# Softmax-maxima split moved from the Pool and Scalar engines to the Vector engine, with a deeper first-pass lead, earlier max transposes, interleaved q/k splitting and chunked gate/up weight loads

A Trainium2 kernel in raw Bass, reviewed for correctness before it was run.

## The reference

~~~python
import numpy as np
import jax
import jax.numpy as jnp
def _softmax(x, axis=-1):
    return jax.nn.softmax(x, axis=axis)
def _gelu(x):
    return jax.nn.gelu(x, approximate=True)
def _silu(x):
    return jax.nn.silu(x)
def _sigmoid(x):
    return jax.nn.sigmoid(x)
def _layernorm(x, axis=-1, eps=1e-05):
    m = jnp.mean(x, axis=axis, keepdims=True)
    v = jnp.var(x, axis=axis, keepdims=True)
    return (x - m) / jnp.sqrt(v + eps)
def _scatter_add(tgt, idx, src, axis=0):
    return tgt.at[idx].add(src)
def _segment_sum(src, seg, n):
    return jax.ops.segment_sum(src, seg, n)
kernel_name = 'mk_seq_postln_d1_jaxref_r8_b17c87'
def setup_inputs(seed: int=0):
    np.random.seed(seed)
    _w = jnp.asarray
    def _L0_attn_setup():
        import jax, jax.numpy as jnp
        import numpy as np
        B, N, D = (8, 128, 512)
        H = 8
        HEAD_DIM = D // H
        E = HEAD_DIM // H
        key = jax.random.key(seed)
        ks = jax.random.split(key, 7)
        s = 0.02
        return {'x': jax.random.normal(ks[0], (B, N, D), dtype=jnp.float32), 'Wqk_w': jax.random.normal(ks[1], (2 * HEAD_DIM, D), dtype=jnp.float32) * s, 'Wqk_b': jnp.zeros((2 * HEAD_DIM,), dtype=jnp.float32), 'Wv_w': jax.random.normal(ks[2], (HEAD_DIM, D), dtype=jnp.float32) * s, 'Wv_b': jnp.zeros((HEAD_DIM,), dtype=jnp.float32), 'Wo_w': jax.random.normal(ks[3], (D, HEAD_DIM), dtype=jnp.float32) * s, 'Wo_b': jnp.zeros((D,), dtype=jnp.float32)}
    _L0_attn_in = _L0_attn_setup()
    def _L0_ffn_setup():
        import jax, jax.numpy as jnp
        import numpy as np
        H = 512
        I = 1792
        G = 128
        def dequant(q, s, g=G):
            O, In = q.shape
            return (q.reshape(O, In // g, g).astype(s.dtype) * s[:, :, None]).reshape(O, In)
        key = jax.random.key(seed)
        ks = jax.random.split(key, 7)
        x = jax.random.normal(ks[0], (2, 256, H), dtype=jnp.float32)
        def mk_qlinear(kq, ksc, out_d, in_d):
            q = jax.random.randint(kq, (out_d, in_d), -8, 8, dtype=jnp.int32)
            s = jax.random.uniform(ksc, (out_d, in_d // G), dtype=jnp.float32, minval=0.005, maxval=0.02)
            return (q, s)
        gate_q, gate_s = mk_qlinear(ks[1], ks[2], I, H)
        up_q, up_s = mk_qlinear(ks[3], ks[4], I, H)
        down_q, down_s = mk_qlinear(ks[5], ks[6], H, I)
        return {'x': x, 'gate_q': gate_q, 'gate_s': gate_s, 'up_q': up_q, 'up_s': up_s, 'down_q': down_q, 'down_s': down_s}
    _L0_ffn_in = _L0_ffn_setup()
    _d = {'L0_attn_x': _L0_attn_in['x'], 'L0_attn_Wqk_w': _L0_attn_in['Wqk_w'], 'L0_attn_Wqk_b': _L0_attn_in['Wqk_b'], 'L0_attn_Wv_w': _L0_attn_in['Wv_w'], 'L0_attn_Wv_b': _L0_attn_in['Wv_b'], 'L0_attn_Wo_w': _L0_attn_in['Wo_w'], 'L0_attn_Wo_b': _L0_attn_in['Wo_b'], 'L0_ffn_gate_q': _L0_ffn_in['gate_q'], 'L0_ffn_gate_s': _L0_ffn_in['gate_s'], 'L0_ffn_up_q': _L0_ffn_in['up_q'], 'L0_ffn_up_s': _L0_ffn_in['up_s'], 'L0_ffn_down_q': _L0_ffn_in['down_q'], 'L0_ffn_down_s': _L0_ffn_in['down_s']}
    _x0 = _d['L0_attn_x']
    _d['L0_attn_x'] = jax.random.normal(jax.random.fold_in(jax.random.key(seed), 1), (2, 1024, 512), dtype=_x0.dtype)
    del _x0
    return _d
def reference(L0_attn_x, L0_attn_Wqk_w, L0_attn_Wqk_b, L0_attn_Wv_w, L0_attn_Wv_b, L0_attn_Wo_w, L0_attn_Wo_b, L0_ffn_gate_q, L0_ffn_gate_s, L0_ffn_up_q, L0_ffn_up_s, L0_ffn_down_q, L0_ffn_down_s):
    def _L0_attn_ref(x, Wqk_w, Wqk_b, Wv_w, Wv_b, Wo_w, Wo_b):
        import jax, jax.numpy as jnp
        import numpy as np
        B, N, D = (8, 128, 512)
        H = 8
        HEAD_DIM = D // H
        E = HEAD_DIM // H
        b, n, _ = x.shape
        qk = (x @ Wqk_w.T + Wqk_b).reshape(b, n, H, E, 2)
        q = jnp.transpose(qk[..., 0], (0, 2, 1, 3))
        k = jnp.transpose(qk[..., 1], (0, 2, 1, 3))
        v = (x @ Wv_w.T + Wv_b).reshape(b, n, H, E)
        v = jnp.transpose(v, (0, 2, 1, 3))
        scores = jnp.einsum('bhqd,bhkd->bhqk', q, k)
        attn = jax.nn.softmax(scores, axis=-1) / jnp.asarray(HEAD_DIM ** 0.5, x.dtype)
        out = jnp.einsum('bhsl,bhlv->bhsv', attn, v)
        out = jnp.transpose(out, (0, 2, 1, 3)).reshape(b, n, H * E)
        return out @ Wo_w.T + Wo_b
    def _L0_ffn_ref(x, gate_q, gate_s, up_q, up_s, down_q, down_s):
        import jax, jax.numpy as jnp
        import numpy as np
        H = 512
        I = 1792
        G = 128
        def dequant(q, s, g=G):
            O, In = q.shape
            return (q.reshape(O, In // g, g).astype(s.dtype) * s[:, :, None]).reshape(O, In)
        Wg = dequant(gate_q, gate_s)
        Wu = dequant(up_q, up_s)
        Wd = dequant(down_q, down_s)
        gate_score = jax.nn.silu(jnp.einsum('bsh,ih->bsi', x, Wg))
        intermediate = gate_score * jnp.einsum('bsh,ih->bsi', x, Wu)
        return jnp.einsum('bsi,hi->bsh', intermediate, Wd)
    x = L0_attn_x
    x = _layernorm(x + _L0_attn_ref(x, L0_attn_Wqk_w, L0_attn_Wqk_b, L0_attn_Wv_w, L0_attn_Wv_b, L0_attn_Wo_w, L0_attn_Wo_b), axis=-1)
    x = _layernorm(x + _L0_ffn_ref(x, L0_ffn_gate_q, L0_ffn_gate_s, L0_ffn_up_q, L0_ffn_up_s, L0_ffn_down_q, L0_ffn_down_s), axis=-1)
    return x
_drawn_inputs = setup_inputs
def setup_inputs(seed=0):
    import zlib
    import numpy as np
    out = dict(_drawn_inputs(seed))
    spreads = {'L0_attn_Wqk_b': (0.0, 0.8), 'L0_attn_Wv_b': (0.0, 0.8), 'L0_attn_Wo_b': (0.0, 0.1)}
    factors = {'L0_attn_Wqk_w': 8.0, 'L0_attn_Wv_w': 8.0, 'L0_attn_Wo_w': 8.0}
    for name, (base, spread) in spreads.items():
        noise = np.random.default_rng([zlib.crc32(name.encode()), seed]).standard_normal(out[name].shape)
        drawn = base * np.exp(spread * noise) if base else spread * noise
        out[name] = jnp.asarray(drawn.astype(out[name].dtype))
    for name, factor in factors.items():
        out[name] = (out[name] * factor).astype(out[name].dtype)
    return out
~~~

## The kernel before

This version passed the check below.

~~~python
from contextlib import ExitStack
import numpy as np
import concourse.bass as bass
from concourse import mybir
ALU = mybir.AluOpType
ACT = mybir.ActivationFunctionType
F32 = mybir.dt.float32
F16 = mybir.dt.float16
BF16 = mybir.dt.bfloat16
I32 = mybir.dt.int32
AX = mybir.AxisListType
P = 128
B, N, D = 2, 1024, 512
T = B * N
H, E = 8, 8
HD = H * E
I = 1792
C = D // P
G = I // P
TB = 512
NB = T // TB
BT = TB // P
KT = N // P
SLOTS = 12
KR = SLOTS * E
MROW = 9 * E
VC = 32
HG = 4
NG = H // HG
STEPS = NG * KT
ALL = NB * STEPS
FG = HG * BT * 2
FIRST = NB * NG * FG
AHEAD = FG + 8
TILES = NB * G
LAG = 6
NM = LAG + 2
EPS = 1e-5
WSCALE = 1024.0
MINUS_ONES = float(np.array([0xBF80BF80], np.uint32).view(np.float32)[0])
def build(nc, x, xT, wqkT, bqk, wvT, bv, woT, gq, gs, uq, us, dq, ds, out):
    ctx = ExitStack()
    with ctx:
        def sb(name, shape, dt):
            return ctx.enter_context(nc.sbuf_tensor(name, shape, dt))
        def sem(name):
            return ctx.enter_context(nc.semaphore(name))
        stack = [sb(f"stack{b}", [P, 2, H * N], BF16) for b in range(B)]
        ks = [stack[b][0:KR, 0, :].rearrange("p (h n) -> p h n", h=H) for b in range(B)]
        qs = [stack[b][0:KR, 1, :].rearrange("p (k h n) -> p k h n", k=N // TB, h=H) for b in range(B)]
        wd = stack[0][:, :, 0:G * D].bitcast(F16).rearrange("p s (g n) -> p s g n", g=G)
        mparts = stack[1][:, 0, 0:2 * NM * TB].bitcast(F16).rearrange("p (s k n) -> p s k n", s=2, k=NM)
        yt = stack[1][:, 1, 0:2 * BT * TB].bitcast(F32).rearrange("p (t n) -> p t n", t=BT)
        arena = sb("arena", [P, NB, C * TB], F32)
        xt = [arena[:, k, :].rearrange("p (c n) -> p c n", c=C) for k in range(2)]
        vst = [arena[:, 2 + b, :].rearrange("p (k h v) -> p k h v", k=KT, h=H) for b in range(B)]
        x1t = [arena[:, k, :].bitcast(F16).rearrange("p (s c n) -> p s c n", s=2, c=C) for k in range(NB)]
        x1 = sb("x1", [P, T // P, D], F32)
        qkf = x1[:, 8:10, :].rearrange("p a n -> p (a n)")
        res1 = x1[:, 10:12, :].rearrange("p a n -> p (a n)")
        part = [x1[:, 12 + i, :].bitcast(BF16) for i in range(3)]
        vtmp = x1[:, 15, :]
        wg = sb("wg", [P, C, I], F16)
        wu = sb("wu", [P, C, I], F16)
        pbuf = sb("pbuf", [P, 4, 2 * TB], F32)
        tmp = pbuf[:, :, :].rearrange("p a (b n) -> p (a b) n", b=2)
        ag, au, sg = [tmp[:, 0 + k, :] for k in range(2)], [tmp[:, 2 + k, :] for k in range(2)], \
            [tmp[:, 4 + k, :] for k in range(2)]
        dqs = sb("dqs", [P, 2, D], F16)
        dsb = sb("dsb", [P, 2, D], F32)
        w32 = sb("w32", [P, D], F32)
        sdr = sb("sdr", [G, D], F32)
        sds = sb("sds", [G, D], F32)
        wqk_s = sb("wqk_s", [P, C, 2 * HD], F32)
        wv_s = sb("wv_s", [P, C, HD], F32)
        wo_s = sb("wo_s", [KR, D], F32)
        bqk_s = sb("bqk_s", [P, 1], F32)
        bv_s = sb("bv_s", [P, 1], F32)
        gs_s = sb("gs_s", [P, G, C], F32)
        us_s = sb("us_s", [P, G, C], F32)
        ident = sb("ident", [P, P], F32)
        eps = sb("eps", [P, 1], F32)
        avt = sb("avt", [P, 2, TB], F32)
        att = sb("att", [P, BT, KR], F32)
        attT = sb("attT", [KR, TB], F32)
        rec = sb("rec", [P, BT, HG], F32)
        mxh = sb("mxh", [P, 2, HG * BT, 2], F32)
        mx = sb("mx", [P, 2, HG * BT], F32)
        maxt = sb("maxt", [HG * BT, 2, P], F32)
        mres = sb("mres", [HG * BT, 2, P], F32)
        mp = sb("mp", [HG * BT, 2, 3, P], BF16)
        st = sb("st", [P, BT, 6], F32)
        mv = sb("mv", [P, BT, 2], F32)
        sd = sb("sd", [P, BT], F32)
        rstd = sb("rstd", [P, BT], F32)
        ps = ctx.enter_context(nc.psum_tensor("ps", [P, 8, TB], F32))
        bank = [ps[:, k, :] for k in range(8)]
        MAXB, AVB, MISC, GUB = 4, 6, 7, 4
        ds_scaled = nc.dram_tensor("ds_scaled", [G, D], F32, kind="Internal").ap()
        s_xt = [[sem(f"xt_loaded{k}_{c}") for c in range(C)] for k in range(2)]
        s_wqk = sem("qk_weights_loaded")
        s_wv = sem("v_weights_loaded")
        s_wo = sem("out_weights_loaded")
        s_x = [sem(f"x_loaded{b}") for b in range(B)]
        s_gu = sem("gate_up_loaded")
        s_sc = sem("gate_up_scales_loaded")
        s_sdr = sem("down_scales_loaded")
        s_sds = sem("down_scales_multiplied")
        s_sdd = sem("down_scales_stored")
        s_dq = [sem(f"down_q_loaded{k}") for k in range(2)]
        s_dsb = [sem(f"down_scales_spread{k}") for k in range(2)]
        s_id = sem("identity_ready")
        s_fill = sem("stack_rows_filled")
        s_zero = sem("v_zeroed")
        s_const = sem("constants_set")
        s_proj = sem("projection_full")
        s_projr = sem("projection_read")
        s_vt = sem("v_transposed")
        s_vc = sem("v_placed")
        s_split = sem("qk_residual_ready")
        s_parts = sem("qk_parts_ready")
        s_stk = [sem(f"k_and_q_block0_stacked{b}") for b in range(B)]
        s_stq = [sem(f"q_block1_stacked{b}") for b in range(B)]
        s_mxf = sem("max_scores_full")
        s_mxr = sem("max_scores_read")
        s_mxc = sem("maxima_combined")
        s_msp = sem("maxima_split")
        s_mrow = sem("max_parts_ready")
        s_mld = [sem(f"max_rows_in_stack{g}") for g in range(NG)]
        s_scf = sem("scores_full")
        s_exp = sem("exp_done")
        s_av = sem("av_step_done")
        s_ave = sem("av_evacuated")
        s_mf = sem("misc_full")
        s_mr = sem("misc_read")
        s_rec = sem("denominators_inverted")
        s_bn = sem("ln_stats_of_tile")
        s_st = sem("ln_mean_variance_ready")
        s_sd = sem("ln_deviation_ready")
        s_rstd = sem("ln_inverse_ready")
        s_x1 = sem("x1_ready")
        s_hi = sem("x1t_high_ready")
        s_w32 = sem("down_weights_dequantised")
        s_wh = sem("down_weights_high_ready")
        s_wl = sem("down_weights_low_ready")
        s_guf = sem("gate_up_full")
        s_a0 = sem("first_group_scaled")
        s_gud = sem("group_added")
        s_silu = sem("silu_done")
        s_mul = sem("inner_ready")
        s_mh = sem("inner_high_ready")
        s_ml = sem("inner_low_ready")
        s_dn = sem("down_tile_done")
        s_dnl = sem("down_last_bank_done")
        s_ye = sem("down_evacuated")
        s_y = sem("down_added")
        s_res = sem("result_ready")
        s_out = sem("output_stored")
        block = ctx.enter_context(nc.Block())
        def misc_at(n):
            uses = []
            if n < ALL and (n + 2) % KT == 0:
                uses.append(("M", (n + 2) // KT, 0))
            f, r = divmod(n - 9, KT)
            if r == 0 and 0 <= f and n < ALL:
                uses.append(("avT", f, 0))
            u, r = divmod(n - STEPS, STEPS)
            if 0 <= u < NB - 1:
                if r == 2:
                    uses.append(("attT", u, 0))
                if 4 <= r < 4 + BT:
                    uses.append(("wo", u, r - 4))
                if 11 <= r < 11 + C:
                    uses.append(("x1T", u, r - 11))
            return [use for use in uses if use[0] != "M" or use[1] < NB * NG]
        tail = [("avT", NB * NG - 1, 0), ("attT", NB - 1, 0)] + [("wo", NB - 1, k) for k in range(BT)] \
            + [None, None] + [("x1T", NB - 1, c) for c in range(C)]
        def tail_at(t, half):
            i = 2 * t + half
            return [tail[i]] if i < len(tail) and tail[i] else []
        misc_order = [("M", 0, 0)] + [use for n in range(ALL) for use in misc_at(n)] + [use for use in tail if use]
        def misc_bank(*use):
            return bank[0] if use in tail else bank[MISC]
        def misc_count(*use):
            return misc_order.index(use) + 1
        @block.sync
        def _(sp):
            def load_xt(b):
                for k in range(2):
                    if b == 0 and k == 0:
                        sp.dma_start(wqk_s[:], wqkT).then_inc(s_wqk, 16)
                    for c in range(C):
                        q0 = (2 * b + k) * TB
                        sp.dma_start(xt[k][:, c, :], xT[c, :, q0:q0 + TB]).then_inc(s_xt[k][c], 16)
                    if b == 0 and k == 0:
                        sp.dma_start(bqk_s[:], bqk).then_inc(s_wqk, 16)
            def to_slots(b, i, block):
                for j in range(3):
                    if block == 0:
                        r = 3 * j + i
                        sp.dma_start(ks[b][r * E:(r + 1) * E, :, :], part[i][HD:2 * HD, :]).then_inc(s_stk[b], 16)
                    r = 3 * i + j
                    sp.dma_start(qs[b][r * E:(r + 1) * E, block, :, :],
                                 part[i][0:HD, block * TB:(block + 1) * TB]).then_inc((s_stk, s_stq)[block][b], 16)
            def stacks(b):
                sp.wait_ge(s_fill, 4)
                for i in range(3):
                    sp.wait_ge(s_parts, 3 * b + i + 1)
                    to_slots(b, i, 0)
            load_xt(0)
            sp.dma_start(wv_s[:], wvT).then_inc(s_wv, 16)
            sp.dma_start(bv_s[:], bv).then_inc(s_wv, 16)
            stacks(0)
            sp.wait_ge(s_proj, 3)
            load_xt(1)
            for i in range(3):
                to_slots(0, i, 1)
            sp.dma_start(wo_s[:], woT).then_inc(s_wo, 16)
            def max_rows(f):
                u, g = divmod(f, NG)
                sp.wait_ge(s_mrow, f + 1)
                sp.wait_ge(s_mxf, (f + 1) * FG)
                b, k = divmod(u, N // TB)
                for i in range(3):
                    dst = qs[b][MROW + i:MROW + i + 1, k, g * HG:(g + 1) * HG, :]
                    sp.dma_start(dst, mp[:, f % 2, i, :]).then_inc(s_mld[g], 16)
            max_rows(0)
            stacks(1)
            for i in range(3):
                to_slots(1, i, 1)
            sp.dma_start(x1[:, 0:8, :], x[0:8].rearrange("t p n -> p t n")).then_inc(s_x[0], 16)
            sp.dma_start(gs_s[:], gs).then_inc(s_sc, 16)
            sp.dma_start(us_s[:], us).then_inc(s_sc, 16)
            sp.dma_start(sdr[:], ds).then_inc(s_sdr, 16)
            max_rows(1)
            sp.wait_ge(s_stk[1], 16 * 18)
            sp.wait_ge(s_stq[1], 16 * 9)
            sp.wait_ge(s_vt, B)
            sp.dma_start(x1[:, 8:16, :], x[8:16].rearrange("t p n -> p t n")).then_inc(s_x[1], 16)
            for f in range(2, NB * NG):
                max_rows(f)
            for blk in range(NB - 1):
                sp.wait_ge(s_res, BT * (blk + 1))
                sp.dma_start(out[blk * BT:(blk + 1) * BT].rearrange("t p n -> p t n"),
                             x1[:, blk * BT:(blk + 1) * BT, :]).then_inc(s_out, 16)
            for t in range(T // P - BT, T // P):
                sp.wait_ge(s_res, t + 1)
                sp.dma_start(out[t], x1[:, t, :]).then_inc(s_out, 16)
            sp.wait_ge(s_out, 16 * (NB - 1 + BT))
        @block.gpsimd
        def _(pool):
            nc.gpsimd.memset(ident[:], 0.0).then_inc(s_id, 1)
            pool.wait_ge(s_id, 1)
            nc.gpsimd.affine_select(out=ident[:], in_=ident[:], compare_op=ALU.not_equal, fill=1.0, base=0,
                                    pattern=[[-1, P]], channel_multiplier=1).then_inc(s_id, 1)
            pool.wait_ge(s_id, 2)
            for b in range(B):
                for k, value in enumerate((MINUS_ONES, 0.0)):
                    if 2 * b + k:
                        pool.wait_ge(s_fill, 2 * b + k)
                    nc.gpsimd.memset(stack[b][64:96, k, :].bitcast(F32), value).then_inc(s_fill, 1)
            def split_max(f):
                pool.wait_ge(s_mr, misc_count("M", f, 0))
                if f >= 2:
                    pool.wait_ge(s_mld[f % NG], 16 * 3 * (f // NG))
                nc.gpsimd.tensor_copy(mp[:, f % 2, 0, :], maxt[:, f % 2, :]).then_inc(s_msp, 1)
                pool.wait_ge(s_msp, 4 * f + 1)
                nc.gpsimd.tensor_tensor(mres[:, 0, :], maxt[:, f % 2, :], mp[:, f % 2, 0, :], ALU.subtract)\
                  .then_inc(s_msp, 1)
                pool.wait_ge(s_msp, 4 * f + 2)
                nc.gpsimd.tensor_copy(mp[:, f % 2, 1, :], mres[:, 0, :]).then_inc(s_msp, 1)
                pool.wait_ge(s_msp, 4 * f + 3)
                nc.gpsimd.tensor_tensor(mres[:, 1, :], mres[:, 0, :], mp[:, f % 2, 1, :], ALU.subtract)\
                  .then_inc(s_msp, 1)
                pool.wait_ge(s_msp, 4 * f + 4)
                nc.gpsimd.tensor_copy(mp[:, f % 2, 2, :], mres[:, 1, :]).then_inc(s_mrow, 1)
            def load_down(g):
                if g >= 2:
                    pool.wait_ge(s_w32, g - 1)
                pool.dma_start(dqs[:, g % 2, :], dq[g]).then_inc(s_dq[g % 2], 16)
                pool.dma_start(dsb[:, g % 2, :], ds_scaled[g:g + 1, :].to_broadcast([P, D])).then_inc(s_dsb[g % 2], 16)
            def down_weights(g):
                if g + 1 < G:
                    load_down(g + 1)
                pool.wait_ge(s_dq[g % 2], 16 * (g // 2 + 1))
                pool.wait_ge(s_dsb[g % 2], 16 * (g // 2 + 1))
                if g:
                    pool.wait_ge(s_wl, g)
                nc.gpsimd.tensor_tensor(w32[:], dqs[:, g % 2, :], dsb[:, g % 2, :], ALU.mult).then_inc(s_w32, 1)
                if g == 0:
                    pool.wait_ge(s_scf, 2 * ALL // B)
                pool.wait_ge(s_w32, g + 1)
                nc.gpsimd.tensor_copy(wd[:, 0, g, :], w32[:]).then_inc(s_wh, 1)
                pool.wait_ge(s_wh, g + 1)
                nc.gpsimd.tensor_tensor(wd[:, 1, g, :], w32[:], wd[:, 0, g, :], ALU.subtract).then_inc(s_wl, 1)
                pool.wait_ge(s_wl, g + 1)
            pool.wait_ge(s_fill, 4)
            split_max(0)
            pool.dma_start(wg[:], gq.rearrange("c p n -> p c n")).then_inc(s_gu, 16)
            split_max(1)
            pool.dma_start(wu[:], uq.rearrange("c p n -> p c n")).then_inc(s_gu, 16)
            pool.wait_ge(s_sds, 1)
            pool.dma_start(ds_scaled, sds[:]).then_inc(s_sdd, 16)
            pool.wait_ge(s_sdd, 16)
            load_down(0)
            for f in range(2, NB * NG):
                pool.wait_ge(s_mrow, f)
                split_max(f)
                pool.wait_ge(s_mrow, f + 1)
                if f >= 4:
                    for g in range(5 * (f - 4), min(5 * (f - 3), G)):
                        down_weights(g)
            def inner_low(t):
                pool.wait_ge(s_mh, t + 1)
                if t:
                    pool.wait_ge(s_ml, t)
                if t >= NM:
                    pool.wait_ge(s_dn, t - NM + 1)
                nc.gpsimd.tensor_tensor(mparts[:, 1, t % NM, :], sg[t % 2], mparts[:, 0, t % NM, :],
                                        ALU.subtract).then_inc(s_ml, 1)
            for t in range(TILES):
                inner_low(t)
                blk, i = divmod(t, G)
                if blk and LAG - 1 <= i < LAG - 1 + BT:
                    k = i - LAG + 1
                    n = BT * (blk - 1) + k
                    pool.wait_ge(s_ml, t + 1)
                    pool.wait_ge(s_ye, n + 1)
                    nc.gpsimd.tensor_tensor(x1[:, n, :], yt[:, k, :], x1[:, n, :], ALU.add).then_inc(s_y, 1)
                    pool.wait_ge(s_y, n + 1)
        @block.scalar
        def _(act):
            def project(b):
                for k in range(2):
                    act.wait_ge(s_proj, 3 * b + k + 1)
                    if b and k == 0:
                        act.wait_ge(s_parts, 3 * b)
                    nc.scalar.activation(qkf[:, k * TB:(k + 1) * TB], bank[k], ACT.Identity, bias=bqk_s[:])\
                      .then_inc(s_projr, 1)
                act.wait_ge(s_proj, 3 * b + 3)
                if b:
                    act.wait_ge(s_vt, b)
                nc.scalar.activation(vtmp, bank[2], ACT.Identity, bias=bv_s[:]).then_inc(s_projr, 1)
            def exps(n):
                for pair in range(2):
                    pi = 2 * n + pair
                    act.wait_ge(s_scf, pi + 1)
                    if n >= 2:
                        act.wait_ge(s_av, n - 1)
                    nc.scalar.activation(pbuf[:, pi % 4, :].rearrange("p (a n) -> p a n", a=2),
                                         ps[:, 2 * (pi % 2):2 * (pi % 2) + 2, :], ACT.Exp).then_inc(s_exp, 1)
            def av_out(f):
                act.wait_ge(s_av, (f + 1) * KT)
                if f >= 2:
                    act.wait_ge(s_mf, misc_count("avT", f - 2, 0))
                nc.scalar.activation(avt[:, f % 2, :], bank[AVB], ACT.Copy).then_inc(s_ave, 1)
            def att_out(u):
                act.wait_ge(s_mf, misc_count("attT", u, 0))
                nc.scalar.activation(attT[:], misc_bank("attT", u, 0)[0:KR, :], ACT.Copy).then_inc(s_mr, 1)
            def max_out(f):
                act.wait_ge(s_mf, misc_count("M", f, 0))
                if f >= 2:
                    act.wait_ge(s_mrow, f - 1)
                nc.scalar.activation(maxt[:, f % 2, :], bank[MISC][0:HG * BT, 0:P], ACT.Copy).then_inc(s_mr, 1)
            def deviation(n):
                act.wait_ge(s_st, n + 1)
                if n:
                    act.wait_ge(s_rstd, n)
                nc.scalar.activation(sd[:], mv[:, :, 1], ACT.Sqrt, bias=eps[:]).then_inc(s_sd, 1)
            def x1_high(u, c):
                act.wait_ge(s_mf, misc_count("x1T", u, c))
                if u == 2:
                    act.wait_ge(s_av, 2 * STEPS)
                nc.scalar.activation(x1t[u][:, 0, c, :], misc_bank("x1T", u, c), ACT.Copy).then_inc(s_hi, 1)
            def misc_out(kind, u, k):
                if kind == "M":
                    max_out(u)
                if kind == "attT":
                    att_out(u)
                if kind == "x1T":
                    x1_high(u, k)
            act.wait_ge(s_wqk, 32)
            act.wait_ge(s_wv, 32)
            act.wait_ge(s_const, 1)
            project(0)
            project(1)
            max_out(0)
            for n in range(ALL):
                exps(n)
                if n and n % KT == 0:
                    av_out(n // KT - 1)
                for use in misc_at(n):
                    misc_out(*use)
                if n > STEPS and n % STEPS == 9:
                    deviation(n // STEPS - 1)
            av_out(NB * NG - 1)
            def silu(t):
                act.wait_ge(s_gud, 6 * t + 5)
                if t >= 2:
                    act.wait_ge(s_ml, t - 1)
                nc.scalar.activation(sg[t % 2], ag[t % 2], ACT.Silu).then_inc(s_silu, 1)
            def inner_high(t):
                act.wait_ge(s_mul, t + 1)
                if t >= NM:
                    act.wait_ge(s_dn, t - NM + 1)
                nc.scalar.activation(mparts[:, 0, t % NM, :], sg[t % 2], ACT.Copy).then_inc(s_mh, 1)
            def down_out(k, blk):
                act.wait_ge(s_dn, G * (blk + 1))
                if blk:
                    act.wait_ge(s_y, BT * (blk - 1) + k + 1)
                nc.scalar.activation(yt[:, k, :], bank[k], ACT.Copy, scale=1.0 / WSCALE).then_inc(s_ye, 1)
            act.wait_ge(s_sc, 32)
            act.wait_ge(s_av, ALL)
            for t in range(TILES + 2):
                blk, i = divmod(t, G)
                if t < TILES:
                    for n, (dst, scl, freed) in enumerate(((ag, gs_s, s_silu), (au, us_s, s_mul))):
                        act.wait_ge(s_guf, 8 * t + n + 1)
                        if t >= 2:
                            act.wait_ge(freed, t - 1)
                        nc.scalar.activation(dst[t % 2], bank[GUB + n], ACT.Copy, scale=scl[:, i, 0:1])\
                          .then_inc(s_a0, 1)
                for use in tail_at(t, 0):
                    misc_out(*use)
                if t < TILES and blk and i == LAG:
                    for k in range(BT):
                        down_out(k, blk - 1)
                if t >= 2:
                    inner_high(t - 2)
                if 1 <= t <= TILES:
                    silu(t - 1)
                for use in tail_at(t, 1):
                    misc_out(*use)
                if t == 3:
                    deviation(NB - 1)
                if t < TILES and blk and i == G - 1:
                    deviation(NB + blk - 1)
            deviation(2 * NB - 1)
        @block.tensor
        def _(pe):
            def projections(b):
                def qk(k, c):
                    pe.wait_ge(s_xt[k][c], 16 * (b + 1))
                    if b and c == 0:
                        pe.wait_ge(s_projr, 3 * b)
                    mm = nc.tensor.matmul(bank[k], wqk_s[:, c, :], xt[k][:, c, :], start=(c == 0), stop=(c == C - 1))
                    if c == C - 1:
                        mm.then_inc(s_proj, 1)
                def v(c):
                    for k in range(2):
                        mm = nc.tensor.matmul(bank[2][k * HD:(k + 1) * HD, :], wv_s[:, c, :], xt[k][:, c, :],
                                              start=(c == 0), stop=(c == C - 1))
                    if c == C - 1:
                        mm.then_inc(s_proj, 1)
                def vt():
                    pe.wait_ge(s_projr, 3 * (b + 1))
                    if b:
                        pe.wait_ge(s_vc, 2 * b)
                    else:
                        pe.wait_ge(s_id, 2)
                    for t in range(BT):
                        mm = nc.tensor.transpose(bank[3][:, t * P:(t + 1) * P], vtmp[:, t * P:(t + 1) * P], ident[:])
                    mm.then_inc(s_vt, 1)
                return [(qk, k, c) for k in range(2) for c in range(C)] + [(v, c) for c in range(C)] + [(vt,)]
            def first_pass(n):
                u, r = divmod(n, H * BT * 2)
                h, r = divmod(r, BT * 2)
                qt, half = divmod(r, 2)
                b, k = divmod(u, N // TB)
                if n % (4 * FG) == 0:
                    pe.wait_ge(s_stk[b], 16 * 18)
                elif n % (2 * FG) == 0:
                    pe.wait_ge(s_stq[b], 16 * 9)
                if n >= 2:
                    pe.wait_ge(s_mxr, n - 1)
                nc.tensor.matmul(bank[MAXB + n % 2], qs[b][:, k, h, qt * P:(qt + 1) * P],
                                 ks[b][:, h, half * TB:(half + 1) * TB], start=True, stop=True).then_inc(s_mxf, 1)
            def misc(kind, u, k):
                if misc_count(kind, u, k) > 1:
                    pe.wait_ge(s_mr, misc_count(kind, u, k) - 1)
                if (kind, u, k) == tail[0]:
                    pe.wait_ge(s_exp, 2 * ALL)
                dst = misc_bank(kind, u, k)
                if kind == "M":
                    pe.wait_ge(s_mxc, u + 1)
                    mm = nc.tensor.transpose(dst[0:HG * BT, 0:P], mx[:, u % 2, :], ident[:])
                elif kind == "avT":
                    pe.wait_ge(s_ave, u + 1)
                    for t in range(BT):
                        mm = nc.tensor.transpose(dst[:, t * P:(t + 1) * P], avt[:, u % 2, t * P:(t + 1) * P], ident[:])
                elif kind == "attT":
                    for t in range(BT):
                        mm = nc.tensor.transpose(dst[0:KR, t * P:(t + 1) * P], att[:, t, :], ident[:])
                elif kind == "wo":
                    if k == 0:
                        pe.wait_ge(s_wo, 16)
                    mm = nc.tensor.matmul(dst, attT[:, k * P:(k + 1) * P], wo_s[:], start=True, stop=True)
                else:
                    pe.wait_ge(s_x1, u + 1)
                    for t in range(BT):
                        mm = nc.tensor.transpose(dst[:, t * P:(t + 1) * P], x1[:, u * BT + t, k * P:(k + 1) * P],
                                                 ident[:])
                mm.then_inc(s_mf, 1)
            def scores(n, pair):
                u, s = divmod(n, STEPS)
                g, kt = divmod(s, KT)
                b, k = divmod(u, N // TB)
                pi = 2 * n + pair
                if kt == 0 and pair == 0:
                    pe.wait_ge(s_mld[g], 16 * 3 * (u + 1))
                if pi >= 2:
                    pe.wait_ge(s_exp, pi - 1)
                elif pi == 0:
                    pe.wait_ge(s_vc, 2 * B)
                for j in range(2):
                    h = g * HG + 2 * pair + j
                    mm = nc.tensor.matmul(bank[2 * (pi % 2) + j], ks[b][:, h, kt * P:(kt + 1) * P],
                                          qs[b][:, k, h, :], start=True, stop=True)
                mm.then_inc(s_scf, 1)
            def av(n):
                u, s = divmod(n, STEPS)
                g, kt = divmod(s, KT)
                b = u * TB // N
                pe.wait_ge(s_exp, 2 * n + 2)
                if n == 0:
                    pe.wait_ge(s_vc, 2 * B)
                if kt == 0 and n:
                    pe.wait_ge(s_ave, n // KT)
                for j in range(HG):
                    mm = nc.tensor.matmul(bank[AVB][j * VC:(j + 1) * VC, :], vst[b][:, kt, g * HG + j, :],
                                          pbuf[:, (2 * n + j // 2) % 4, (j % 2) * TB:(j % 2 + 1) * TB],
                                          start=(kt == 0), stop=(kt == KT - 1))
                mm.then_inc(s_av, 1)
            def piece(p):
                p[0](*p[1:])
            pe.wait_ge(s_wqk, 32)
            for n, p in enumerate(projections(0)):
                if n == 2 * C:
                    pe.wait_ge(s_wv, 32)
                piece(p)
            later = projections(1)
            for n in range(AHEAD):
                first_pass(n)
                if n >= 8 and n % 2 and later:
                    piece(later.pop(0))
                if n == FG + 2:
                    misc("M", 0, 0)
            for n in range(ALL):
                ahead = [AHEAD + 4 * n + j for j in range(4) if AHEAD + 4 * n + j < FIRST]
                for pair in range(2):
                    scores(n, pair)
                    for m in ahead[pair:pair + 1]:
                        first_pass(m)
                if n:
                    av(n - 1)
                for m in ahead[2:]:
                    first_pass(m)
                for use in misc_at(n):
                    misc(*use)
            av(ALL - 1)
            def down(t):
                blk, i = divmod(t, G)
                pe.wait_ge(s_ml, t + 1)
                if t == 0:
                    pe.wait_ge(s_wl, G)
                    pe.wait_ge(s_mr, len(misc_order))
                if i == 0 and blk:
                    pe.wait_ge(s_ye, BT * blk)
                for k in range(BT):
                    for n, (a, w) in enumerate(((0, 0), (0, 1), (1, 0))):
                        mm = nc.tensor.matmul(bank[k], mparts[:, a, t % NM, k * P:(k + 1) * P], wd[:, w, i, :],
                                              start=(i == 0 and n == 0), stop=(i == G - 1 and n == 2))
                    if t == TILES - 1:
                        mm.then_inc(s_dnl, 1)
                if t < TILES - 1:
                    mm.then_inc(s_dn, 1)
            pe.wait_ge(s_gu, 32)
            pe.wait_ge(s_mxr, FIRST)
            pe.wait_ge(s_mr, len(misc_order) - len([use for use in tail if use]))
            for t in range(TILES + LAG):
                blk, i = divmod(t, G)
                if t < TILES:
                    for j in range(8):
                        c, n = divmod(j, 2)
                        w = (wg, wu)[n]
                        if j < 4:
                            if t:
                                pe.wait_ge(s_gud, 6 * (t - 1) + j + 3)
                            elif j == AVB - GUB:
                                pe.wait_ge(s_ave, NB * NG)
                        elif j < 6:
                            pe.wait_ge(s_a0, 2 * t + j - 3)
                        else:
                            pe.wait_ge(s_gud, 6 * t + j - 5)
                        for a in range(2):
                            mm = nc.tensor.matmul(bank[GUB + j % 4], w[:, c, i * P:(i + 1) * P], x1t[blk][:, a, c, :],
                                                  start=(a == 0), stop=(a == 1))
                        mm.then_inc(s_guf, 1)
                        if j in (2, 6):
                            for use in tail_at(t, j // 4):
                                misc(*use)
                if t >= LAG:
                    down(t - LAG)
        @block.vector
        def _(dve):
            nc.vector.memset(eps[:], EPS).then_inc(s_const, 1)
            nc.vector.memset(att[:], 0.0).then_inc(s_zero, 1)
            nc.vector.memset(arena[:, 2:4, :], 0.0).then_inc(s_zero, 1)
            dve.wait_ge(s_zero, 2)
            nc.vector.memset(att[:, :, HD:HD + 1], 1.0)
            for b in range(B):
                nc.vector.memset(vst[b][:, :, :, E:E + 1], float(HD) ** 0.5)
            def split(b):
                dve.wait_ge(s_projr, 3 * b + 2)
                if b:
                    dve.wait_ge(s_stk[b - 1], 16 * 18)
                    dve.wait_ge(s_stq[b - 1], 16 * 9)
                nc.vector.tensor_copy(part[0], qkf).then_inc(s_parts, 1)
                dve.wait_ge(s_parts, 3 * b + 1)
                nc.vector.tensor_tensor(res1, qkf, part[0], ALU.subtract).then_inc(s_split, 1)
                dve.wait_ge(s_split, b + 1)
                nc.vector.tensor_copy(part[1], res1).then_inc(s_parts, 1)
                dve.wait_ge(s_parts, 3 * b + 2)
                nc.vector.tensor_tensor(part[2], res1, part[1], ALU.subtract).then_inc(s_parts, 1)
            def place_v(b):
                dve.wait_ge(s_vt, b + 1)
                for k in range(2):
                    src = bank[3].rearrange("p (t k h e) -> p t k h e", t=BT, k=2, h=H)[:, :, k, :, :]
                    nc.vector.tensor_copy(vst[b][:, k * BT:(k + 1) * BT, :, 0:E], src).then_inc(s_vc, 1)
            def reduce(n):
                f, r = divmod(n, HG * BT * 2)
                qh, half = divmod(r, 2)
                dve.wait_ge(s_mxf, n + 1)
                nc.vector.tensor_reduce(mxh[:, f % 2, qh, half:half + 1], bank[MAXB + n % 2], AX.X, ALU.max)\
                  .then_inc(s_mxr, 1)
            def combine(f):
                dve.wait_ge(s_mxr, (f + 1) * HG * BT * 2)
                if f >= 2:
                    dve.wait_ge(s_mf, misc_count("M", f - 2, 0))
                nc.vector.tensor_tensor(mx[:, f % 2, :], mxh[:, f % 2, :, 0], mxh[:, f % 2, :, 1], ALU.max)\
                  .then_inc(s_mxc, 1)
            def normalise(f):
                dve.wait_ge(s_mf, misc_count("avT", f, 0))
                g = f % NG
                src = misc_bank("avT", f, 0).rearrange("p (t h v) -> p t h v", t=BT, h=HG)
                nc.vector.reciprocal(rec[:], src[:, :, :, E]).then_inc(s_rec, 1)
                dve.wait_ge(s_rec, f + 1)
                dst = att[:, :, g * HG * E:(g + 1) * HG * E].rearrange("p t (h e) -> p t h e", h=HG)
                nc.vector.tensor_tensor(dst, src[:, :, :, 0:E], rec[:].unsqueeze(3).to_broadcast([P, BT, HG, E]),
                                        ALU.mult).then_inc(s_mr, 1)
            def add_attention(u, t):
                dve.wait_ge(s_mf, misc_count("wo", u, t))
                if t == 0:
                    dve.wait_ge(s_x[u * TB // N], 16)
                x1_t = x1[:, u * BT + t, :]
                nc.vector.tensor_tensor(x1_t, misc_bank("wo", u, t), x1_t, ALU.add).then_inc(s_mr, 1)
                dve.wait_ge(s_mr, misc_count("wo", u, t))
                nc.vector.bn_stats(st[:, t, :], x1_t).then_inc(s_bn, 1)
            def mean_variance(n):
                dve.wait_ge(s_bn, BT * (n + 1))
                for t in range(BT):
                    op = nc.vector.bn_aggr(mv[:, t, :], st[:, t, :])
                op.then_inc(s_st, 1)
            def apply(n, done):
                blk = n % NB
                dve.wait_ge(s_sd, n + 1)
                nc.vector.reciprocal(rstd[:], sd[:]).then_inc(s_rstd, 1)
                dve.wait_ge(s_rstd, n + 1)
                for t in range(BT):
                    x1_t = x1[:, blk * BT + t, :]
                    op = nc.vector.tensor_scalar(x1_t, x1_t, mv[:, t, 0:1], rstd[:, t:t + 1], ALU.subtract, ALU.mult)
                    if done is s_res:
                        op.then_inc(s_res, 1)
                if done is not s_res:
                    op.then_inc(done, 1)
            def x1_low(u, c):
                dve.wait_ge(s_hi, u * C + c + 1)
                nc.vector.tensor_tensor(x1t[u][:, 1, c, :], misc_bank("x1T", u, c), x1t[u][:, 0, c, :], ALU.subtract)\
                  .then_inc(s_mr, 1)
            split(0)
            place_v(0)
            def misc_read(kind, u, k):
                if kind == "avT":
                    normalise(u)
                if kind == "wo":
                    add_attention(u, k)
                if kind == "x1T":
                    x1_low(u, k)
            def maxima(n):
                reduce(n)
                if (n + 1) % FG == 0:
                    combine(n // FG)
            for n in range(AHEAD):
                maxima(n)
                if n == 28:
                    split(1)
                if n == AHEAD - 2:
                    place_v(1)
            for n in range(ALL):
                for j in range(4):
                    if AHEAD + 4 * n + j < FIRST:
                        maxima(AHEAD + 4 * n + j)
                if n == 4:
                    dve.wait_ge(s_sdr, 16)
                    nc.vector.tensor_scalar(sds[:], sdr[:], WSCALE, None, ALU.mult).then_inc(s_sds, 1)
                for use in misc_at(n):
                    misc_read(*use)
                if n > STEPS and n % STEPS == 8:
                    mean_variance(n // STEPS - 1)
                if n > STEPS and n % STEPS == 10:
                    apply(n // STEPS - 1, s_x1)
            def product(t):
                dve.wait_ge(s_silu, t + 1)
                dve.wait_ge(s_gud, 6 * t + 6)
                nc.vector.tensor_tensor(sg[t % 2], sg[t % 2], au[t % 2], ALU.mult).then_inc(s_mul, 1)
            def stats(blk, t):
                dve.wait_ge(s_y, BT * blk + t + 1)
                nc.vector.bn_stats(st[:, t, :], x1[:, blk * BT + t, :]).then_inc(s_bn, 1)
            for t in range(TILES + 1):
                blk, i = divmod(t, G)
                if t < TILES:
                    for j in range(2, 8):
                        c, n = divmod(j, 2)
                        acc, scl = ((ag, gs_s), (au, us_s))[n]
                        dve.wait_ge(s_guf, 8 * t + j + 1)
                        if c == 1:
                            dve.wait_ge(s_a0, 2 * t + n + 1)
                        else:
                            dve.wait_ge(s_gud, 6 * t + j - 3)
                        nc.vector.scalar_tensor_tensor(out=acc[t % 2], in0=bank[GUB + j % 4], scalar=scl[:, i, c:c + 1],
                                                       in1=acc[t % 2], op0=ALU.mult, op1=ALU.add).then_inc(s_gud, 1)
                        if j in (3, 7):
                            for use in tail_at(t, j // 4):
                                misc_read(*use)
                if 1 <= t <= TILES:
                    product(t - 1)
                if t == 2:
                    mean_variance(NB - 1)
                if t == 3:
                    apply(NB - 1, s_x1)
                if t < TILES and blk and LAG + 3 <= i < LAG + 3 + BT:
                    stats(blk - 1, i - LAG - 3)
                if t < TILES and blk and i == LAG + 2 + BT:
                    mean_variance(NB + blk - 1)
                if blk >= 2 and i == 0:
                    apply(NB + blk - 2, s_res)
            for k in range(BT):
                n = (NB - 1) * BT + k
                dve.wait_ge(s_dnl, k + 1)
                nc.vector.scalar_tensor_tensor(out=x1[:, n, :], in0=bank[k], scalar=1.0 / WSCALE, in1=x1[:, n, :],
                                               op0=ALU.mult, op1=ALU.add).then_inc(s_y, 1)
                stats(NB - 1, k)
            mean_variance(2 * NB - 1)
            apply(2 * NB - 1, s_res)
def kernel(L0_attn_x, L0_attn_Wqk_w, L0_attn_Wqk_b, L0_attn_Wv_w, L0_attn_Wv_b, L0_attn_Wo_w, L0_attn_Wo_b,
           L0_ffn_gate_q, L0_ffn_gate_s, L0_ffn_up_q, L0_ffn_up_s, L0_ffn_down_q, L0_ffn_down_s):
    import concourse.bacc as bacc
    from concourse.bass_utils import run_bass_kernel_spmd
    x = np.asarray(L0_attn_x).reshape(T, D)
    wqk, bqk = np.asarray(L0_attn_Wqk_w), np.asarray(L0_attn_Wqk_b)
    wqk = wqk.reshape(H, E, 2, D).transpose(2, 1, 0, 3).reshape(2 * HD, D)
    bqk = bqk.reshape(H, E, 2).transpose(2, 1, 0).reshape(2 * HD, 1)
    bv = np.asarray(L0_attn_Wv_b)
    wo = np.zeros((KR, D), np.float32)
    wo[0:HD] = np.asarray(L0_attn_Wo_w).T
    wo[HD] = np.asarray(L0_attn_Wo_b)
    arrays = {
        "x": x.reshape(T // P, P, D),
        "xT": x.T.reshape(C, P, T),
        "wqkT": wqk.T.reshape(C, P, 2 * HD).transpose(1, 0, 2),
        "bqk": bqk,
        "wvT": np.asarray(L0_attn_Wv_w).T.reshape(C, P, HD).transpose(1, 0, 2),
        "bv": np.concatenate([bv, bv]).reshape(2 * HD, 1),
        "woT": wo,
        "gq": np.asarray(L0_ffn_gate_q).T.reshape(C, P, I),
        "gs": np.asarray(L0_ffn_gate_s).reshape(G, P, C).transpose(1, 0, 2),
        "uq": np.asarray(L0_ffn_up_q).T.reshape(C, P, I),
        "us": np.asarray(L0_ffn_up_s).reshape(G, P, C).transpose(1, 0, 2),
        "dq": np.asarray(L0_ffn_down_q).T.reshape(G, P, D),
        "ds": np.asarray(L0_ffn_down_s).T,
    }
    arrays = {name: np.ascontiguousarray(a) for name, a in arrays.items()}
    nc = bacc.Bacc("TRN2", target_bir_lowering=False, num_devices=1)
    args = [nc.dram_tensor(name, a.shape, mybir.dt.from_np(a.dtype), kind="ExternalInput").ap()
            for name, a in arrays.items()]
    out = nc.dram_tensor("out", (T // P, P, D), F32, kind="ExternalOutput").ap()
    build(nc, *args, out)
    r = run_bass_kernel_spmd(nc, [arrays], core_ids=[0])
    return r.results[0]["out"].reshape(B, N, D)
~~~

## The change

The change shortens the path from first-pass score maxima to the max rows in the stacked q operand. The Vector engine now splits the transposed maxima into three bf16 parts straight from PSUM, so the Scalar copy into `maxt` and the Pool arithmetic disappear. The first pass runs 44 tiles ahead instead of 40, and each max transpose after M0 is issued one step earlier, between the two score pairs. The batch-1 q/k split is spread between reductions so that first-pass banks keep draining, and Pool, without the max split, now loads gate/up weights per chunk before preparing down weights.

~~~diff
--- before.py
+++ after.py
@@ -30,9 +30,9 @@
 STEPS = NG * KT
 ALL = NB * STEPS
 FG = HG * BT * 2
 FIRST = NB * NG * FG
-AHEAD = FG + 8
+AHEAD = FG + 12
 TILES = NB * G
 LAG = 6
 NM = LAG + 2
 EPS = 1e-5
@@ -85,9 +85,8 @@
         attT = sb("attT", [KR, TB], F32)
         rec = sb("rec", [P, BT, HG], F32)
         mxh = sb("mxh", [P, 2, HG * BT, 2], F32)
         mx = sb("mx", [P, 2, HG * BT], F32)
-        maxt = sb("maxt", [HG * BT, 2, P], F32)
         mres = sb("mres", [HG * BT, 2, P], F32)
         mp = sb("mp", [HG * BT, 2, 3, P], BF16)
         st = sb("st", [P, BT, 6], F32)
         mv = sb("mv", [P, BT, 2], F32)
@@ -158,10 +157,10 @@
         s_out = sem("output_stored")
         block = ctx.enter_context(nc.Block())
         def misc_at(n):
             uses = []
-            if n < ALL and (n + 2) % KT == 0:
-                uses.append(("M", (n + 2) // KT, 0))
+            if n < ALL and (n + 3) % KT == 0:
+                uses.append(("M", (n + 3) // KT, 0))
             f, r = divmod(n - 9, KT)
             if r == 0 and 0 <= f and n < ALL:
                 uses.append(("avT", f, 0))
             u, r = divmod(n - STEPS, STEPS)
@@ -258,23 +257,8 @@
                 for k, value in enumerate((MINUS_ONES, 0.0)):
                     if 2 * b + k:
                         pool.wait_ge(s_fill, 2 * b + k)
                     nc.gpsimd.memset(stack[b][64:96, k, :].bitcast(F32), value).then_inc(s_fill, 1)
-            def split_max(f):
-                pool.wait_ge(s_mr, misc_count("M", f, 0))
-                if f >= 2:
-                    pool.wait_ge(s_mld[f % NG], 16 * 3 * (f // NG))
-                nc.gpsimd.tensor_copy(mp[:, f % 2, 0, :], maxt[:, f % 2, :]).then_inc(s_msp, 1)
-                pool.wait_ge(s_msp, 4 * f + 1)
-                nc.gpsimd.tensor_tensor(mres[:, 0, :], maxt[:, f % 2, :], mp[:, f % 2, 0, :], ALU.subtract)\
-                  .then_inc(s_msp, 1)
-                pool.wait_ge(s_msp, 4 * f + 2)
-                nc.gpsimd.tensor_copy(mp[:, f % 2, 1, :], mres[:, 0, :]).then_inc(s_msp, 1)
-                pool.wait_ge(s_msp, 4 * f + 3)
-                nc.gpsimd.tensor_tensor(mres[:, 1, :], mres[:, 0, :], mp[:, f % 2, 1, :], ALU.subtract)\
-                  .then_inc(s_msp, 1)
-                pool.wait_ge(s_msp, 4 * f + 4)
-                nc.gpsimd.tensor_copy(mp[:, f % 2, 2, :], mres[:, 1, :]).then_inc(s_mrow, 1)
             def load_down(g):
                 if g >= 2:
                     pool.wait_ge(s_w32, g - 1)
                 pool.dma_start(dqs[:, g % 2, :], dq[g]).then_inc(s_dq[g % 2], 16)
@@ -285,32 +269,28 @@
                 pool.wait_ge(s_dq[g % 2], 16 * (g // 2 + 1))
                 pool.wait_ge(s_dsb[g % 2], 16 * (g // 2 + 1))
                 if g:
                     pool.wait_ge(s_wl, g)
+                else:
+                    pool.wait_ge(s_fill, 4)
                 nc.gpsimd.tensor_tensor(w32[:], dqs[:, g % 2, :], dsb[:, g % 2, :], ALU.mult).then_inc(s_w32, 1)
                 if g == 0:
                     pool.wait_ge(s_scf, 2 * ALL // B)
                 pool.wait_ge(s_w32, g + 1)
                 nc.gpsimd.tensor_copy(wd[:, 0, g, :], w32[:]).then_inc(s_wh, 1)
                 pool.wait_ge(s_wh, g + 1)
                 nc.gpsimd.tensor_tensor(wd[:, 1, g, :], w32[:], wd[:, 0, g, :], ALU.subtract).then_inc(s_wl, 1)
                 pool.wait_ge(s_wl, g + 1)
-            pool.wait_ge(s_fill, 4)
-            split_max(0)
-            pool.dma_start(wg[:], gq.rearrange("c p n -> p c n")).then_inc(s_gu, 16)
-            split_max(1)
-            pool.dma_start(wu[:], uq.rearrange("c p n -> p c n")).then_inc(s_gu, 16)
+            pool.wait_ge(s_stk[0], 16 * 18)
+            for c in range(C):
+                pool.dma_start(wg[:, c, :], gq[c]).then_inc(s_gu, 16)
+                pool.dma_start(wu[:, c, :], uq[c]).then_inc(s_gu, 16)
             pool.wait_ge(s_sds, 1)
             pool.dma_start(ds_scaled, sds[:]).then_inc(s_sdd, 16)
             pool.wait_ge(s_sdd, 16)
             load_down(0)
-            for f in range(2, NB * NG):
-                pool.wait_ge(s_mrow, f)
-                split_max(f)
-                pool.wait_ge(s_mrow, f + 1)
-                if f >= 4:
-                    for g in range(5 * (f - 4), min(5 * (f - 3), G)):
-                        down_weights(g)
+            for g in range(G):
+                down_weights(g)
             def inner_low(t):
                 pool.wait_ge(s_mh, t + 1)
                 if t:
                     pool.wait_ge(s_ml, t)
@@ -356,13 +336,8 @@
                 nc.scalar.activation(avt[:, f % 2, :], bank[AVB], ACT.Copy).then_inc(s_ave, 1)
             def att_out(u):
                 act.wait_ge(s_mf, misc_count("attT", u, 0))
                 nc.scalar.activation(attT[:], misc_bank("attT", u, 0)[0:KR, :], ACT.Copy).then_inc(s_mr, 1)
-            def max_out(f):
-                act.wait_ge(s_mf, misc_count("M", f, 0))
-                if f >= 2:
-                    act.wait_ge(s_mrow, f - 1)
-                nc.scalar.activation(maxt[:, f % 2, :], bank[MISC][0:HG * BT, 0:P], ACT.Copy).then_inc(s_mr, 1)
             def deviation(n):
                 act.wait_ge(s_st, n + 1)
                 if n:
                     act.wait_ge(s_rstd, n)
@@ -372,10 +347,8 @@
                 if u == 2:
                     act.wait_ge(s_av, 2 * STEPS)
                 nc.scalar.activation(x1t[u][:, 0, c, :], misc_bank("x1T", u, c), ACT.Copy).then_inc(s_hi, 1)
             def misc_out(kind, u, k):
-                if kind == "M":
-                    max_out(u)
                 if kind == "attT":
                     att_out(u)
                 if kind == "x1T":
                     x1_high(u, k)
@@ -383,9 +356,8 @@
             act.wait_ge(s_wv, 32)
             act.wait_ge(s_const, 1)
             project(0)
             project(1)
-            max_out(0)
             for n in range(ALL):
                 exps(n)
                 if n and n % KT == 0:
                     av_out(n // KT - 1)
@@ -550,14 +522,18 @@
                 for pair in range(2):
                     scores(n, pair)
                     for m in ahead[pair:pair + 1]:
                         first_pass(m)
+                    for use in misc_at(n):
+                        if pair == 0 and use[0] == "M":
+                            misc(*use)
                 if n:
                     av(n - 1)
                 for m in ahead[2:]:
                     first_pass(m)
                 for use in misc_at(n):
-                    misc(*use)
+                    if use[0] != "M":
+                        misc(*use)
             av(ALL - 1)
             def down(t):
                 blk, i = divmod(t, G)
                 pe.wait_ge(s_ml, t + 1)
@@ -573,9 +549,9 @@
                     if t == TILES - 1:
                         mm.then_inc(s_dnl, 1)
                 if t < TILES - 1:
                     mm.then_inc(s_dn, 1)
-            pe.wait_ge(s_gu, 32)
+            pe.wait_ge(s_gu, 16 * 2 * C)
             pe.wait_ge(s_mxr, FIRST)
             pe.wait_ge(s_mr, len(misc_order) - len([use for use in tail if use]))
             for t in range(TILES + LAG):
                 blk, i = divmod(t, G)
@@ -615,14 +591,18 @@
                 if b:
                     dve.wait_ge(s_stk[b - 1], 16 * 18)
                     dve.wait_ge(s_stq[b - 1], 16 * 9)
                 nc.vector.tensor_copy(part[0], qkf).then_inc(s_parts, 1)
+                yield
                 dve.wait_ge(s_parts, 3 * b + 1)
                 nc.vector.tensor_tensor(res1, qkf, part[0], ALU.subtract).then_inc(s_split, 1)
+                yield
                 dve.wait_ge(s_split, b + 1)
                 nc.vector.tensor_copy(part[1], res1).then_inc(s_parts, 1)
+                yield
                 dve.wait_ge(s_parts, 3 * b + 2)
                 nc.vector.tensor_tensor(part[2], res1, part[1], ALU.subtract).then_inc(s_parts, 1)
+                yield
             def place_v(b):
                 dve.wait_ge(s_vt, b + 1)
                 for k in range(2):
                     src = bank[3].rearrange("p (t k h e) -> p t k h e", t=BT, k=2, h=H)[:, :, k, :, :]
@@ -638,8 +618,23 @@
                 if f >= 2:
                     dve.wait_ge(s_mf, misc_count("M", f - 2, 0))
                 nc.vector.tensor_tensor(mx[:, f % 2, :], mxh[:, f % 2, :, 0], mxh[:, f % 2, :, 1], ALU.max)\
                   .then_inc(s_mxc, 1)
+            def split_max(f):
+                dve.wait_ge(s_mf, misc_count("M", f, 0))
+                if f >= 2:
+                    dve.wait_ge(s_mld[f % NG], 16 * 3 * (f // NG))
+                rows = bank[MISC][0:HG * BT, 0:P]
+                nc.vector.tensor_copy(mp[:, f % 2, 0, :], rows).then_inc(s_msp, 1)
+                dve.wait_ge(s_msp, 3 * f + 1)
+                nc.vector.tensor_tensor(mres[:, 0, :], rows, mp[:, f % 2, 0, :], ALU.subtract).then_inc(s_mr, 1)
+                dve.wait_ge(s_mr, misc_count("M", f, 0))
+                nc.vector.tensor_copy(mp[:, f % 2, 1, :], mres[:, 0, :]).then_inc(s_msp, 1)
+                dve.wait_ge(s_msp, 3 * f + 2)
+                nc.vector.tensor_tensor(mres[:, 1, :], mres[:, 0, :], mp[:, f % 2, 1, :], ALU.subtract)\
+                  .then_inc(s_msp, 1)
+                dve.wait_ge(s_msp, 3 * f + 3)
+                nc.vector.tensor_copy(mp[:, f % 2, 2, :], mres[:, 1, :]).then_inc(s_mrow, 1)
             def normalise(f):
                 dve.wait_ge(s_mf, misc_count("avT", f, 0))
                 g = f % NG
                 src = misc_bank("avT", f, 0).rearrange("p (t h v) -> p t h v", t=BT, h=HG)
@@ -676,11 +671,14 @@
             def x1_low(u, c):
                 dve.wait_ge(s_hi, u * C + c + 1)
                 nc.vector.tensor_tensor(x1t[u][:, 1, c, :], misc_bank("x1T", u, c), x1t[u][:, 0, c, :], ALU.subtract)\
                   .then_inc(s_mr, 1)
-            split(0)
+            for _ in split(0):
+                pass
             place_v(0)
             def misc_read(kind, u, k):
+                if kind == "M":
+                    split_max(u)
                 if kind == "avT":
                     normalise(u)
                 if kind == "wo":
                     add_attention(u, k)
@@ -692,9 +690,13 @@
                     combine(n // FG)
             for n in range(AHEAD):
                 maxima(n)
                 if n == 28:
-                    split(1)
+                    pieces = split(1)
+                if n >= 28 and n % 2 == 0 and n < 36:
+                    next(pieces)
+                if n == FG + 4:
+                    split_max(0)
                 if n == AHEAD - 2:
                     place_v(1)
             for n in range(ALL):
                 for j in range(4):
~~~

## The check

The check is the build for the chip, then a run in the instruction-level simulator with its race detector on. The run must end, and the outputs must be finite and agree with the reference within bounds. The ways it can end:

A. it passes
B. a data race: two accesses to the same memory (SBUF, PSUM or DRAM) that nothing orders, a PSUM bank conflict among them
C. a semaphore race: a wait that different increments can meet, or an increment or clear that is not ordered with a wait and can change what the wait sees
D. deadlock or hang: instructions wait on each other for ever, whether the build finds the cycle, the simulator stops, or the run times out
E. NaN or inf turns up in an output or on the way
F. wrong values: finite, but they differ from the reference by more than the check allows
G. a read of memory that was never written or still holds another tile's data, or an access out of bounds
H. the build refuses the kernel: no space, an operand or instruction that the hardware rules do not allow, or a check of the builder such as low-precision accumulation
I. the chip stops the program with an error

## The review, before the run

**Max transpose against its producers (highest risk).** M f now runs at step 8f-3, for f = 1..7 at n = 5, 13, …, 53; n = 61 gives 8 and is filtered out.
- With `AHEAD` = 44, first pass 32f+31 is issued at step 8f-4, j = 3. Vector runs `combine(f)` in that same step.
- PE's `pe.wait_ge(s_mxc, u + 1)` therefore depends only on an earlier step. 44+4n reaches 256 exactly at n = 53, so M7 also follows `combine(7)`.

**Misc chain order.** `misc_at` lists M first in a step, and PE issues M before the other kinds. `misc_order` therefore matches at the shared steps (n = 21, 29, 37, 45, 53).
- Every use still increments `s_mr` once. For M it is the subtract that reads `rows`.
- The earlier `tensor_copy` read of bank 7 has finished by then, through `dve.wait_ge(s_msp, 3 * f + 1)`. PE cannot rewrite the bank under either read.

**Deadlock with M in mid-step.** At n = 29, M4 waits for the read of x1T c=1 from step 28.
- That needs Scalar past `exps(28)`, hence `s_av` ≥ 27, which PE issued in step 28. It also needs Vector past step 28's four reductions, whose matmuls are issued too.
- Vector's later reductions in step 29 need matmuls after M4, but M4 needs nothing from Vector's step 29.
- The later misc use in the step needs `split_max`, which needs all four reductions; `ahead[2:]` is issued first.

**Startup.** The `later` list has 13 pieces at odd n from 9: qk ends at 23, v at 31, vt at 33.
- Vector's first split piece at n = 28 needs `s_projr` ≥ 5, available after 23. The four `next(pieces)` calls fall at 28, 30, 32 and 34, so the fourth operation is issued.
- M0 is at PE n = 34, `split_max(0)` at 36, `place_v(1)` at 42. Sync's `max_rows(0)`, then `stacks(1)`, find `s_mrow` and `s_parts` already on their way.

**Semaphore counts.** `s_msp` rises three times per f, and its waits are 3f+1, 3f+2 and 3f+3. The last copy gives `s_mrow`. `s_gu` receives 8 × 16 = 128 and PE waits `16 * 2 * C` = 128.

**`mp` and `mres` reuse.** `mp[:, f % 2]` waits `s_mld[f % NG]` ≥ 48·(f//2), the finished DMAs of f-2.
- `mres[:, 0]` is covered by the `s_msp` waits.
- `mres[:, 1]` has no direct `s_mrow` wait on Vector. The old read still reaches the new write through `s_mrow`, the max-row DMA, `s_mld`, scores at 8(f-1), M f and `s_mf`. This also holds for f = 1.

**`mxh`/`mx`.** `combine(f)` waits for M f-2. The first reduction of f+2 comes from a matmul issued after M f, which waited on `combine(f)`.

**Pool.** The removed `split_max` waits guarded nothing else.
- `wd` overlays stack[0]. The writes keep `s_scf` ≥ 64, which covers all batch-0 scores, the earlier first passes and the max-row DMAs that PE waited on.
- The memset ordering is kept by the new `pool.wait_ge(s_fill, 4)` at g = 0.
- `s_sds` comes from Vector step 4. Its load is issued before `max_rows(1)`, so there is no cycle.
- Sync's load over `qkf`/`part`/`vtmp` still waits `s_stk[1]`, `s_stq[1]` and `s_vt`.

**Operands.** The PSUM subtract has one PSUM input and one bf16 SBUF input, both at partition 0. Narrow outputs go to SBUF. Per the Trainium skill's PSUM page, Vector may read PSUM with one tensor input from there. The weight chunks `wg[:, c, :]` and `gq[c]` are both [128, 1792], and the casting DMA stays on Pool. No reference to `maxt` remains.

**Numerics.** The three-part split has the same arithmetic. All 16 × 128 values are written before the DMA reads them.

**Least trust:** the five-operation `split_max` on Vector, because it sits in the queue that drains the first-pass banks and its `mres[:, 1]` reuse has no direct `s_mrow` wait.

Chances: A 90%, B 3%, C 2%, D 2%, E 0.5%, F 1%, G 0.5%, H 0.8%, I 0.2%.

Forecast: A.

## The result

The version passed the check.

## Which parts matter

Each of these was run through the same check:

- the change without its part at lines 642 to 696 (from `def normalise(f):`) of the kernel before: deadlocked ("DeadlockException: Deadlock detected! / simulate(): machine quiescent with 37 timeline(s) still parked — deadlock: /   core 0 I-1871: parked on DeviceAcquire { device: Engine { engine: PE, component: WAIT_STAGE }, role: OTHER, parts: DeviceParts { mask: 65535, mode: 0 } }")

## Why

**Max transpose in mid-step.** PE now issues M f between the two score pairs of step 8f-3, behind `pe.wait_ge(s_mxc, u + 1)`. With `AHEAD = FG + 12`, the last first-pass tile of group f, number 32f+31, is 44 + 4n + 3 at n = 8f-4. All its matmuls therefore stand ahead of M f in PE's code, and `combine(f)` needs nothing behind M f.

The small slip here is to keep `AHEAD = FG + 8`. Tile 32f+31 would then be `ahead[3]` of step 8f-3 itself. In PE's order M f (the waiter) would stand before that matmul (the holder of what `combine(f)` needs), so PE would wait for its own later instruction. This variant was not run.

**Bank 7 and the `s_mr` chain.** Each misc use waits for `misc_count(kind, u, k) - 1` reads, so the order in `misc_order` must be PE's order. `misc_at` lists M first, and PE issues M first and the others after `ahead[2:]`. They share steps 21, 29, 37, 45 and 53.

For M the single `s_mr` increment sits on the subtract, the second reader of `rows`. `dve.wait_ge(s_msp, 3 * f + 1)` puts the first reader before it. An increment on the first copy instead would have let PE overwrite the bank under the subtract (not run).

**Vector's own chain in `split_max`.** `s_msp` rises three times per f and is awaited at 3f+1, 3f+2 and 3f+3. Keeping the old factor 4 would stall at f = 1: the first wait would ask for 5 when only 4 increments had been issued (not run).

**`mp` and `mres`.** `dve.wait_ge(s_mld[f % NG], 16 * 3 * (f // NG))` holds `mp[:, f % 2]` until the DMAs of f-2 have landed. `mres[:, 1]` is ordered indirectly. Its last read raises `s_mrow`, which releases the max-row DMA; that raises `s_mld`, on which the scores of step 8(f-1) wait. M f comes later in PE's order, and `split_max(f)` waits for it through `s_mf`.

**`split` as a generator.** With `yield` in it, `split(0)` emits nothing unless something iterates it. `for _ in split(0):` does so, and for batch 1 `next(pieces)` runs at n = 28, 30, 32 and 34, which issues all four operations.

**The run with a part left out.** That part holds `split_max`, both drivers of `split` and both `split_max` call sites. The yields lie outside it. Without it, `split(0)` and `split(1)` are bare calls that emit no instruction, so nothing raises `s_parts`.

By the code, Sync then stops in `stacks(0)` at `sp.wait_ge(s_parts, 3 * b + i + 1)`, ahead of the DMAs that raise `s_stk[0]`. PE, after `projections(0)`, stops in `first_pass(0)` at `pe.wait_ge(s_stk[b], 16 * 18)`. Vector, after `place_v(0)`, stops on `s_mxf`. The tool reported a deadlock with an instruction parked on acquiring PE's wait stage, which fits.

**Not settled.** The message names no semaphore, and the part removed several things at once. It does not show separately that the missing `split_max` would hang, although nothing else would then raise `s_mrow`. No run tested `AHEAD`, the mid-step position, the chunked weight loads or the Pool reordering on their own.

## On a chip

The pass does not show that the shorter max path is faster on hardware. It also leaves open the trn2 bug that the Trainium skill's VectorE page describes, where high-rate semaphore increments from one engine can deadlock another, so that kernels with dense completion increments from several engines should space them; this kernel moves five increments per group onto Vector. The first point rests on nothing shown beyond the check's scope, the second on that page and the code.

## The review in hindsight

The forecast was right. The deciding step was the mid-step trace: "PE's `pe.wait_ge(s_mxc, u + 1)` therefore depends only on an earlier step", worked out from 44 + 4n + 3 = 32f + 31. The indirect order for `mres[:, 1]` was also followed to its end.

There is one slip: "hence `s_av` ≥ 27, which PE issued in step 28". The 27th increment is on `av(26)`, which PE issues in step 27, so the conclusion stands with more room.

There is one omission. The review counted the `next(pieces)` calls but passed over `for _ in split(0):`, although `yield` makes that loop necessary for any of the batch-0 split to be emitted. The run with the part left out removed that driver, among others, and deadlocked.

## What to carry to other kernels

When an instruction-emitting Python function gains a `yield`, check that every call is iterated to its last instruction: a bare call emits nothing, and the semaphore increments inside it are missing. In the run with the drivers and the moved split left out, the program deadlocked. When a wait is moved earlier within a step, recompute which of the same engine's later instructions its producer needs, with the lead constant put in as a number.
